# A change to a kernel

A Trainium2 kernel in raw Bass for eight cores. Each change is traced through the code before it is run; then its result is given, and at the end why.

## The inputs

From the reference program:

~~~python
kernel_name = 'mk_seq_postln_d1_jaxref_1024_76fb9e'
def setup_inputs(seed: int = 0):
    np.random.seed(seed)
    _w = jnp.asarray
    def _L0_attn_setup():
        import jax, jax.numpy as jnp
        import numpy as np
        N_HEADS = 16
        ROPE_BASE = 10000.0
        def _rope_tables(seq_len, d_head, dtype):
            inv_freq = 1.0 / ROPE_BASE ** (jnp.arange(0, d_head, 2, dtype=jnp.float32) / d_head)
            t = jnp.arange(seq_len, dtype=jnp.float32)
            freqs = t[:, None] * inv_freq[None, :]
            return (jnp.cos(freqs).astype(dtype), jnp.sin(freqs).astype(dtype))
        def _apply_rope(x, cos, sin):
            half = x.shape[-1] // 2
            x1, x2 = (x[..., :half], x[..., half:])
            return jnp.concatenate([x1 * cos - x2 * sin, x2 * cos + x1 * sin], axis=-1)
        key = jax.random.key(seed)
        k1, k2, k3 = jax.random.split(key, 3)
        d_model = 1024
        x = jax.random.normal(k1, (2, 2048, d_model), dtype=jnp.float32)
        w_qkv = jax.random.normal(k2, (d_model, 3 * d_model), dtype=jnp.float32) * d_model ** (-0.5)
        w_out = jax.random.normal(k3, (d_model, d_model), dtype=jnp.float32) * d_model ** (-0.5)
        return {'x': x, 'w_qkv': w_qkv, 'w_out': w_out}
    _L0_attn_in = _L0_attn_setup()
    def _L0_ffn_setup():
        import jax, jax.numpy as jnp
        import numpy as np
        HIDDEN = 1024
        INNER = 4096
        def _weight_quant(w):
            scale = 1.0 / jnp.clip(jnp.mean(jnp.abs(w)), 1e-05)
            wq = jnp.clip(jnp.round(w * scale), -1.0, 1.0) / scale
            return w + jax.lax.stop_gradient(wq - w)
        def _act_quant(x):
            scale = 127.0 / jnp.clip(jnp.max(jnp.abs(x), axis=-1, keepdims=True), 1e-05)
            xq = jnp.clip(jnp.round(x * scale), -128.0, 127.0) / scale
            return x + jax.lax.stop_gradient(xq - x)
        def _bitlinear(x, w):
            return jnp.einsum('bsi,oi->bso', _act_quant(x), _weight_quant(w))
        key = jax.random.key(seed)
        k0, k1, k2, k3 = jax.random.split(key, 4)
        x = jax.random.normal(k0, (4, 2048, HIDDEN), dtype=jnp.float32)
        w_gate = jax.random.normal(k1, (INNER, HIDDEN), dtype=jnp.float32) / np.sqrt(HIDDEN)
        w_up = jax.random.normal(k2, (INNER, HIDDEN), dtype=jnp.float32) / np.sqrt(HIDDEN)
        w_down = jax.random.normal(k3, (HIDDEN, INNER), dtype=jnp.float32) / np.sqrt(INNER)
        return {'x': x, 'w_gate': w_gate, 'w_up': w_up, 'w_down': w_down}
    _L0_ffn_in = _L0_ffn_setup()
    _d = {
        "L0_attn_x": _L0_attn_in["x"],
        "L0_attn_w_qkv": _L0_attn_in["w_qkv"],
        "L0_attn_w_out": _L0_attn_in["w_out"],
        "L0_ffn_w_gate": _L0_ffn_in["w_gate"],
        "L0_ffn_w_up": _L0_ffn_in["w_up"],
        "L0_ffn_w_down": _L0_ffn_in["w_down"],
    }
    _x0 = _d["L0_attn_x"]
    _d["L0_attn_x"] = jax.random.normal(jax.random.fold_in(jax.random.key(seed), 1), (8, 2048, 1024), dtype=_x0.dtype)
    del _x0
    return _d
~~~

## The kernel

This version passes the check below. Parts that the changes do not touch are left out, as marked.

~~~python
import contextlib
import numpy as np
import ml_dtypes
import concourse.bass as bass
import concourse.mybir as mybir
from concourse.bass_utils import run_bass_kernel_spmd
F32 = mybir.dt.float32
F16 = mybir.dt.float16
BF16 = mybir.dt.bfloat16
FP8 = mybir.dt.float8e4
AF = mybir.ActivationFunctionType
ALU = mybir.AluOpType
AXX = mybir.AxisListType.X
S = 2048
D = 1024
H = 16
DH = 64
NP = 8
INNER = 4096
NT = 16
NW = INNER * D
CSTAB = 25.0
UN = 2048
INV2PI = float(np.float32(1.0 / (2.0 * np.pi)))
TPI_HI = float(np.float32(2.0 * np.pi))
TPI_LO = float(np.float32(2.0 * np.pi - np.float64(np.float32(2.0 * np.pi))))
PI_CL = float(np.nextafter(np.float32(np.pi), np.float32(0.0)))
# ... lines 28 to 30 left out
CONST_VALS = [0.0, -CSTAB, 1e-5, RND16, -RND16]
NCST = 16
SB0 = 16512
SBEND = 229368
class Waits:
    def __init__(self, e):
        self.e = e
        self.passed = {}
    def fresh(self, s, v):
        if v <= self.passed.get(s.name, 0):
            return False
        self.passed[s.name] = v
        return True
    def wait_ge(self, s, v):
        if self.fresh(s, v):
            self.e.wait_ge(s, v)
    def on(self, ins, s, v):
        if self.fresh(s, v):
            ins.wait_op(s, v, "sem-ge")
        return ins
# ... lines 51 to 72 left out
    def at(self, table, k):
        return table.get(k, ())
NK = 4
NR = 7
NE = 5
NDIAG = 3
STEPS = [(c, j, kc) for c in range(NP) for j in range(4) for kc in range(4 * j + 3)]
NSTEP = len(STEPS)
NIT = NSTEP // 2 + 1
NFILL = 64 * (NP - 1)
NPRE = 15
def plan_phase1():
    P = Plan()
# ... lines 86 to 96 left out
    for c in range(7):
        if c + 2 < 8:
            k = next(k for k in range(len(rest)) if rest[k][0] != "B" or rest[k][2] < 16 - NK)
            seq += rest[:k] + [("qk", c + 2)]
            seq += rest[k:per]
# ... lines 102 to 104 left out
    def kept(u):
        return u[0] == "B" and u[2] >= 16 - NK
# ... lines 107 to 111 left out
    def top_up(i):
        if len(P.slot) < len(loads):
            P.slot.append(i)
            P.ord.append(uses[i])
            uses[i] += 1
            return [("load", len(P.slot) - 1)]
        return []
# ... lines 119 to 125 left out
    def put(table, k, v):
        table.setdefault(k, []).append(v)
    def after(n, fn):
        later.append((clock[0] + n, fn))
    def tick():
        clock[0] += 1
        due = [f for d, f in later if d <= clock[0]]
        later[:] = [(d, f) for d, f in later if d > clock[0]]
        for f in due:
            f()
        return clock[0]
    roped = set()
    def rope(c, w):
        def fin():
            put(P.rope, clock[0], (c, w))
            roped.add((c, w))
        def swap(half):
            put(P.swap, clock[0], (c, w, half))
            if half:
                after(11 if c else 5, fin)
        after(1 if c == 0 else 2, lambda: swap(0))
        after(1 if c == 0 else 3, lambda: swap(1))
    thr_due = []
    thr_done = set()
    def put_sp(jobs):
        for job in jobs:
            put(P.sp, clock[0], job)
    P.terns = []
    P.hold = {}
    def item():
        u = seq.pop(0)
        k = clock[0]
        if kept(u):
            L = P.load_of[("A", u[1], u[2])]
        else:
            L = taken[0]
# ... lines 162 to 165 left out
        if u[0] == "qk":
            after(2, lambda: put_sp(top_up(i)))
        elif u[0] == "A":
            if u[2] < 16 - NK or u[1] == 2:
                after(2, lambda: put_sp(top_up(i)))
            if u[2] == 15:
# ... lines 172 to 176 left out
            def store():
                put_sp([("tern", n)])
                put_sp(top_up(i))
# ... lines 180 to 198 left out
    got = 0.0
    rate = len(seq) / float(NSTEP - 52)
    early = {"tg": 0, "tu": 0, "wo": 0, "in": 0}
    nwo = [0]
    c = 0
    aoput = set()
    def last_pair():
# ... lines 206 to 216 left out
            def put_wo(q):
                put(P.wo, clock[0], q)
                nwo[0] += 1
                i = P.slot[P.load_of[("wo", q)]]
                if i < 4:
                    put_sp([("tu", i)])
            for q in range(4):
                after(1 + q, lambda q=q: put_wo(q))
        if early["wo"] and not early["in"] and nwo[0] == 4 and 4 * (NP - 1) in aoput:
# ... lines 226 to 238 left out
            after(n + 10, lambda: put(P.norm1b, clock[0], 1))
    for it in range(NIT):
        s = 2 * it
        pf0 = done_f
        pre = []
        pthr = []
        if s < NSTEP:
            c, j, kc = STEPS[s]
            if j == 0 and kc == 0:
                while not all((c, w) in roped for w in range(2)):
# ... lines 249 to 255 left out
        for q in (s - 2, s - 1):
            if 0 <= q < NSTEP and STEPS[q][2] == 4 * STEPS[q][1] + 2:
                n = 4 * STEPS[q][0] + STEPS[q][1]
                def norm(n=n):
                    put(P.norm, clock[0], n)
                    after(2, lambda: (put_sp([("ao", n)]), aoput.add(n)))
                lead = 4 if STEPS[q][0] < NP - 1 else 2
                if STEPS[q][2] == 4 * STEPS[q][1] + 2:
                    after(lead, norm)
        f0 = done_f
        thr = []
        if s < NSTEP:
            share += 5.4 if c == 0 else 3.56
            while done_f < NFILL and share >= 1:
# ... lines 270 to 301 left out
def build_program():
    nc = bass.Bass("TRN2", target_bir_lowering=False)
    d_x = nc.dram_tensor("x", [S, D], F32, kind="ExternalInput").ap()
    d_xu = nc.dram_tensor("xu", [8, 128, UN], F32, kind="ExternalInput").ap()
    d_wqk = nc.dram_tensor("wqk", [8, 128, UN], F32, kind="ExternalInput").ap()
    d_wv = nc.dram_tensor("wv", [4, 128, UN], F32, kind="ExternalInput").ap()
    d_wo = nc.dram_tensor("wo", [4, 128, UN], F32, kind="ExternalInput").ap()
    d_wg = nc.dram_tensor("wg", [16, 128, UN], F32, kind="ExternalInput").ap()
    d_wu = nc.dram_tensor("wu", [16, 128, UN], F32, kind="ExternalInput").ap()
    d_wd = nc.dram_tensor("wd", [16, 128, UN], F32, kind="ExternalInput").ap()
    d_cst = nc.dram_tensor("cst", [128, NCST], F32, kind="ExternalInput").ap()
    d_pos = nc.dram_tensor("pos", [128, 512], F32, kind="ExternalInput").ap()
    d_ones = nc.dram_tensor("ones", [128, 128], F32, kind="ExternalInput").ap()
    d_out = nc.dram_tensor("out", [S, D], F32, kind="ExternalOutput").ap()
    d_tern = [nc.dram_tensor(f"tern{m}", [128, 16 * UN], FP8, kind="Internal").ap()
              for m in range(2)]
    d_aor = nc.dram_tensor("aor", [NP, 128, S], BF16, kind="Internal").ap()
    d_hq = nc.dram_tensor("hqs", [NT, 128, INNER], F16, kind="Internal").ap()
    d_y1 = nc.dram_tensor("y1s", [NT, 128, D], F32, kind="Internal").ap()
    d_tab = nc.dram_tensor("tab", [3, 32, S], BF16, kind="Internal").ap()
    P = plan_phase1()
    es = contextlib.ExitStack()
    with es:
        def sem(name):
            return es.enter_context(nc.semaphore(name))
        def sems(name, n):
            return [sem(f"{name}{i}") for i in range(n)]
        place = {"n": 0}
        def at(name, off, shape, dt):
            place["n"] += 1
            size = int(np.prod(shape[1:])) * mybir.dt.size(dt)
            assert SB0 + off + size <= SBEND, (off, shape)
            t = nc.alloc_sbuf_tensor_at(f"{name}_{place['n']}", [shape[0], int(np.prod(shape[1:]))],
                                        dt, offset=SB0 + off)
            v = t[:]
            if len(shape) == 3:
                v = v.rearrange("p (a b) -> p a b", a=shape[1])
            if len(shape) == 4:
                v = v.rearrange("p (a b c) -> p a b c", a=shape[1], b=shape[2])
            return v
        K = 1024
        cst = at("cst", 0, [128, NCST], F32)
        ones = at("ones", 320, [128, 128], F32)
        part = at("part", 832, [128, 3, 16], F32)
        wsc = at("wsc", 1024, [128, 16], F32)
        tiny = at("tiny", 1088, [128, 64], F32)
        dsc = at("dsc", 64, [128, NT], F32)
        st2 = at("st2", 128, [128, 40], F32)
        st = at("st", 1344, [128, 180], F32)
        onesb = at("onesb", 2080, [128, 32], BF16)
        O = 2208
        o_xT = O
        o_V = o_xT + 32 * K
        o_QK = o_V + 32 * K
        o_cs = o_QK + 24 * K
        o_E = o_cs + 8 * K
        o_LR = o_E + 10 * K
        o_ao = o_LR + 8 * K
        o_wqk = o_ao + 2 * K
        o_swp = o_wqk + 8 * K
        o_pb = o_swp + 8 * K
        o_ring = o_pb + 16 * K
        xT = at("xT", o_xT, [128, 8, S], BF16)
        V = at("V", o_V, [128, NT, H * DH], BF16)
        QK = [[at("QK", o_QK + (2 * b + w) * 4 * K, [128, S], BF16) for w in range(2)] for b in range(3)]
        cosT = at("cosT", o_cs, [128, S], BF16)
        sinT = at("sinT", o_cs + 4 * K, [128, S], BF16)
        EZ = at("E", o_E, [128, 6, 1024], BF16)
        E = [EZ[:, i, :].rearrange("p (a b) -> p a b", a=2) for i in range(5)]
        Lb = [at("Lb", o_E + (12 + i) * K, [128, 256], F32) for i in range(2)]
        Rb = [at("Rb", o_E + (14 + i) * K, [128, 256], F32) for i in range(2)]
        ao = [at("ao", o_ao + i * K, [128, 512], BF16) for i in range(2)]
        wqk = [at("wqk", o_wqk + i * 4 * K, [128, 8, 256], BF16) for i in range(2)]
        swp = [at("swp", o_swp + i * 4 * K, [128, S], BF16) for i in range(2)]
        wv = at("wv", o_pb, [128, 8, 1024], BF16)
        cmp_ = [at("cmp", o_pb + i * 4 * K, [128, UN], FP8) for i in range(2)]
        f8o = [at("f8o", o_pb + 8 * K + i * 2 * K, [128, UN], FP8) for i in range(4)]
        ring = [at("ring", o_ring + i * 8 * K, [128, UN], F32) for i in range(NR)]
        tb = [at("tb", o_E + i * 2 * K, [128, 512], F32) for i in range(8)]
        tbb = [at("tbb", o_E + (16 + i) * K, [128, 512], BF16) for i in range(3)]
        TG = at("TG", o_xT, [128, 8, 4096], FP8)
        TD = at("TD", o_V, [128, 32, 1024], FP8)
        TU = at("TU", o_ring, [128, 8, 4096], FP8)
        wo = at("wo", o_wqk, [128, 8, 1024], BF16)
        h = at("h", o_QK, [128, 8, 512], F32)
        y2 = at("y2", o_QK + 16 * K, [128, 1024], F32)
        xqT = [at("xqT", o_cs + i * 2 * K, [128, 8, 128], BF16) for i in range(2)]
        sg = [at("sg", o_cs + 4 * K + i * K, [128, 512], BF16) for i in range(2)]
        hq = at("hq", o_E, [128, 8, 512], F16)
        hqT = at("hqT", o_LR, [128, 32, 128], BF16)
        y1 = [at("y1", o_pb + i * 4 * K, [128, 1024], F32) for i in range(2)]
        yr = [at("yr", o_pb + (2 + i) * 4 * K, [128, 1024], F32) for i in range(2)]
        o_tail = o_ring + 32 * K
        xt = [at("xt", o_tail + i * 8 * K, [128, 1024], F32) for i in range(2)]
        aot = [at("aot", o_tail + 4 * K + i * 8 * K, [128, 8, 128], BF16) for i in range(2)]
        xq = at("xq", o_tail + 6 * K, [128, 1024], F16)
        xraw = at("xraw", o_tail + 14 * K, [128, 8, 128], F16)
        hraw = at("hraw", o_tail + 16 * K, [128, 32, 128], F16)
        dstg = [at("dstg", o_tail + 16 * K, [128, UN], F32), at("dstg", o_LR, [128, UN], F32)]
        dcmp = [at("dcmp", o_QK + 16 * K + i * 2 * K, [128, UN], FP8) for i in range(2)]
        def banks(name, n=1):
            return es.enter_context(nc.psum_tensor(name, [128, n * 512], F32))[:]
        SCB = [banks(f"sc_{i}", 2) for i in range(2)]
        AV = [banks(f"av_{i}") for i in range(2)]
        SU = banks("su")
        PJ = banks("pj")
        SC = [b.rearrange("p (a b) -> p a b", a=2) for b in SCB]
        VB = [SCB[i // 2][:, (i % 2) * 512:(i % 2 + 1) * 512] for i in range(4)]
        G = [SCB[0][:, i * 512:(i + 1) * 512] for i in range(2)]
        U = [SCB[1][:, i * 512:(i + 1) * 512] for i in range(2)]
        OP = PJ
        def c_(i):
            return cst[:, i:i + 1]
        for i, v in enumerate(CONST_VALS):
            nc.const_aps.register(F32, v, c_(3 + i))
        s_cst = sem("cst_in")
        s_pos = sem("pos_in")
        s_one = sem("ones_in")
        s_ring = sems("ring_in", NR)
        s_rfree = sems("ring_taken", NR)
        s_arg = sem("sin_arg")
        s_sin = sem("sin_done")
        s_cos = sem("cos_done")
        s_tabw = sem("tab_out")
        s_tabr = sem("tab_back")
        s_init = sem("pool_init")
        s_v = sem("v_group")
        s_vc = sem("v_copied")
        s_pj = sem("proj_group")
        s_qk = sem("proj_copied")
        s_sw = sems("swap_in", 2)
        s_rope = sem("roped")
        s_sc = sem("scored")
        s_exp = sem("exped")
        s_mask = sem("masked")
        s_at = sem("attended")
        s_ln = sem("sums_read")
        s_rb = sem("inverse")
        s_ao = sem("ao_ready")
        s_aost = sems("ao_stored", 2)
        s_tern = sem("tern_unit")
        s_ts = sems("tern_stored", 4)
        s_psum = sem("abs_total")
        s_mn = sem("mean_mm")
        s_me = sem("mean_read")
        s_thr = sem("threshold")
        s_dch = sem("dve_step")
        s_ach = sem("act_step")
        s_wo = sem("wo_cast")
        s_w = sems("w_in", 8)
        s_aoin = sems("aot_in", 2)
        s_xin = sems("xt_in", 2)
        s_op = sem("op_done")
        s_opr = sem("op_read")
        s_st1 = sem("stats1")
        s_rs1 = sem("rstd1")
        s_y1 = sem("y1_ready")
        s_x1 = sem("xscale_ready")
        s_y1st = sems("y1_stored", 2)
        s_xq = sem("xq_ready")
        s_xr = sem("x_turned")
        s_xT = sem("xqT_ready")
        s_g = sem("gate_chunk")
        s_sg = sem("silu_done")
        s_u = sem("up_chunk")
        s_h = sem("h_chunk")
        s_gs = sem("gscale_ready")
        s_hs = sem("hscale_ready")
        s_hq = sem("hq_chunk")
        s_hst = sems("hq_stored", 4)
        s_hr = sems("h_turned", 4)
# ... lines 473 to 484 left out
        NV = 32
        LASTAT = NSTEP
        gmean, umean, dmean = wsc[:, 2:3], wsc[:, 6:7], wsc[:, 10:11]
        def ring_full(L):
            return s_ring[P.slot[L]], 16 * (P.ord[L] + 1)
        def ring_used(L):
            return s_rfree[P.slot[L]], P.ord[L] + 1
        def L_x(nb, hf):
            return P.load_of[("x", 2 * nb + hf)]
        def parts_of(s):
            c, j, kc = STEPS[s]
            if kc == 4 * j + 2:
                return [(kc, 256, 0), (kc + 1, 384, 256)]
            lo = max(0, kc - 4 * j) * 128
            return [(kc, lo, lo)]
        diag = [s for s in range(NSTEP) if STEPS[s][2] >= 4 * STEPS[s][1]]
        diag_no = {s: i + 1 for i, s in enumerate(diag)}
        def is_last(q):
            return STEPS[q][2] == 4 * STEPS[q][1] + 2
        def block_of(q):
            return 4 * STEPS[q][0] + STEPS[q][1]
        block_end = {block_of(q): q for q in range(NSTEP) if is_last(q)}
        def group_of(p):
            if p < 8:
                return 0, 1 - p % 2, p // 2, p % 2
            q = p - 8
            return 1 + q // 8, 1 - q % 8 // 4, q % 4, 0
        def p_rope(c, w):
            return 8 * c + (7 - w if c == 0 else 7 - 4 * w)
        def col(t, i):
            k = (t % 5) * 36 + i
            return st[:, k:k + 1]
        def cols(t, i, n):
            k = (t % 5) * 36 + i
            return st[:, k:k + n]
        def cols2(t, i, n):
            k = (t % 2) * 20 + i
            return st2[:, k:k + n]
        def half(ap, hf):
            return ap[:, hf * 512:(hf + 1) * 512]
        LAGD = 4
        block = es.enter_context(nc.Block())
        @block.tensor
        def _(e):
            sy = Waits(e)
            def proj_mm(c, w, nb, bank, kc, a, z):
                return e.matmul(bank[a:z, :], wqk[c % 2][:, kc, w * 128 + a:w * 128 + z],
                                xT[:, kc, nb * 512:(nb + 1) * 512], start=(kc == 0), stop=(kc == 7))
            def proj_first(p):
                c, w, nb, b = group_of(p)
                sy.wait_ge(*ring_used(P.load_of[("qk", c)]))
                sy.wait_ge(*ring_used(L_x(nb, 0)))
                sy.wait_ge(*ring_used(L_x(nb, 1)))
                if p == 8:
                    sy.wait_ge(s_qk, 7)
                elif p > 8:
                    sy.wait_ge(s_qk, p)
                elif p >= 2:
                    sy.wait_ge(s_qk, p - 1)
            for g in range(NV):
                if g in (0, 8, 16):
                    for p in {0: (0, 1), 8: (2, 3), 16: (4, 5, 6, 7)}[g]:
                        c, w, nb, b = group_of(p)
                        proj_first(p)
                        for kc in range(8):
                            ins = proj_mm(c, w, nb, (PJ, SU)[b], kc, 0, 128)
                        ins.then_inc(s_pj, 1)
                nb, hf, tq = g // 8, g % 8 // 4, 4 * (g // 8) + g % 4
# ... lines 553 to 560 left out
                                   wv[:, kc, hf * 512:(hf + 1) * 512], start=(kc == 0), stop=(kc == 7))
                ins.then_inc(s_v, 1)
            def scores(s):
                c, j, kc = STEPS[s]
                Q, Kt = QK[c % 3]
                sy.wait_ge(s_rope, 2 * c + 2)
                if s < 2:
                    sy.wait_ge(s_vc, 30 + 2 * s)
                else:
                    sy.wait_ge(s_exp, s - 1)
                for k, lo, a in parts_of(s):
                    for hh in range(2):
                        p0 = hh * 64
                        ins = e.matmul(SC[s % 2][:, hh, a:a + 512 - lo],
                                       Kt[p0:p0 + 64, k * 128:(k + 1) * 128],
                                       Q[p0:p0 + 64, j * 512 + lo:(j + 1) * 512], start=True, stop=True)
                ins.then_inc(s_sc, 1)
            def attend(q, what):
                c, j, kc = STEPS[q]
                n = block_of(q)
                if what == 0:
                    if q in diag_no:
                        sy.wait_ge(s_mask, diag_no[q])
                    else:
                        sy.wait_ge(s_exp, q + 1)
                    for k, _lo, _a in parts_of(q):
                        sy.wait_ge(s_vc, 8 * (k // 4) + 4 * (c // 4) + k % 4 + 1)
                    sy.wait_ge(s_init, 2)
                    if kc == 0 and n >= 2:
                        sy.wait_ge(s_ao, n - 1)
                elif kc == 0:
                    if n == 0:
                        sy.wait_ge(s_qk, 8)
                    else:
                        sy.wait_ge(s_ln, n)
                for k, lo, at_ in parts_of(q):
                    for d in (range(2) if what == 0 else (0,)):
                        for par in range(2):
                            bs = [b for b in (par, par + 2) if b * 128 >= lo]
                            for hh in range(2 if bs else 0):
                                r = 32 * (2 * par + hh)
                                out = (AV[n % 2][r:r + 32, d * 256:(d + 1) * 256] if what == 0
                                       else SU[r:r + 32, 0:256])
                                src = E[q % NE][:, hh, :]
                                if len(bs) == 2:
                                    out = out.rearrange("p (b i) -> p b i", b=2)
                                    src = src.rearrange("p (b o i) -> p b o i", b=2, o=2)[:, :, par, :]
                                else:
                                    out = out[:, 128 * (bs[0] // 2):128 * (bs[0] // 2) + 128]
                                    a = bs[0] * 128 - lo + at_
                                    src = src[:, a:a + 128]
                                if k == 0 and what == 0 and d == 0:
                                    z = q % NE
                                    out = AV[n % 2][r:r + 32, :].rearrange("p (d b i) -> p d b i", d=2, b=2)
                                    src = EZ[:, z:6:5 - z, hh * 512:(hh + 1) * 512].rearrange(
                                        "p d (b o i) -> p d b o i", b=2, o=2)[:, :, :, par, :]
                                v = (2 * c + hh) * 64 + d * 32
                                lhs = (V[:, k, v:v + 32], onesb)[what]
                                end = k == 4 * j + 2 + par and (d == 1 or what == 1)
                                ins = e.matmul(out, lhs, src, start=k == 0 and d == 0, stop=end)
                if what == 1:
                    ins.then_inc(s_at, 1)
            def fill(f):
                p, kc = 8 + f // 8, f % 8
                c, w, nb, b = group_of(p)
                if kc == 0:
                    proj_first(p)
                    sy.wait_ge(s_me, means[0])
                proj_mm(c, w, nb, PJ, kc, 0, 64)
                ins = proj_mm(c, w, nb, PJ, kc, 64, 128)
                if kc == 7:
                    ins.then_inc(s_pj, 1)
            def outproj(t, hf, cs):
                if cs[0] == 0:
                    sy.wait_ge(s_aoin[t % 2], 32 * (t // 2 + 1))
                    sy.wait_ge(s_wo, 4)
                    if t or hf:
                        sy.wait_ge(s_opr, 2 * t + hf)
                    else:
                        sy.wait_ge(s_qk, 64)
                        sy.wait_ge(s_me, 3)
                for c in cs:
                    ins = e.matmul(OP, aot[t % 2][:, c, :], wo[:, c, hf * 512:(hf + 1) * 512],
                                   start=(c == 0), stop=(c == 7))
                if cs[-1] == 7:
                    ins.then_inc(s_op, 1)
            means = [0]
            late = []
            for it in range(NIT):
                for f in range(*P.pre_fill[it]):
                    fill(f)
                s = 2 * it
                if s < NSTEP:
                    scores(s)
                    scores(s + 1)
                qs = [q for q in (s - 2, s - 1) if 0 <= q < NSTEP]
                masked = any(q in diag_no for q in qs)
                if masked:
                    for f in range(*P.fill[it]):
                        fill(f)
                for q in qs:
                    attend(q, 0)
                for q in late + qs:
                    if q != qs[-1] or STEPS[q][2]:
                        attend(q, 1)
                late = [q for q in qs[-1:] if STEPS[q][2] == 0]
                if not masked:
                    for f in range(*P.fill[it]):
                        fill(f)
                for m in P.thr[it]:
                    sy.wait_ge(s_psum, m + 1)
                    sy.wait_ge(s_one, 16)
                    sy.wait_ge(s_qk, 8 + P.fill[it][1] // 8)
                    e.matmul(PJ[:, 0:1], ones, tiny[:, m:m + 1], start=True, stop=True).then_inc(s_mn, 1)
                    means[0] = m + 1
                for k in P.slots[it]:
                    for t, hf, a in P.at(P.op, k):
                        outproj(t, hf, range(4 * a, 4 * a + 4))
            def gate_up(t, n):
                i = 8 * t + n
                for what in range(2):
                    bank, W = ((G, TG), (U, TU))[what]
                    sy.wait_ge(s_xT, t + 1)
                    sy.wait_ge(s_w[4 * what + n // 2], 16)
                    if i < 2:
                        sy.wait_ge(s_exp, NSTEP - 1 + what)
                    elif what == 0:
                        sy.wait_ge(s_sg, i - 1)
                    else:
                        sy.wait_ge(s_h, i - 1)
                    for kc in range(8):
                        ins = e.matmul(bank[n % 2], xqT[t % 2][:, kc, :], W[:, n, kc * 512:(kc + 1) * 512],
                                       start=(kc == 0), stop=(kc == 7))
                    ins.then_inc((s_g, s_u)[what], 1)
            def down(t, dst, last):
                order = [(kc, hf) for kc in range(32) for hf in range(2)]
                if last:
                    order = [(kc, hf) for hf in range(2) for kc in range(32)]
                for kc, hf in order:
                    if kc == 0:
                        if t == 0:
                            sy.wait_ge(s_ao, 32)
                        elif t < NT - LAGD:
                            sy.wait_ge(s_ev, 2 * (t - 1) + hf + 1)
                        elif t == NT - LAGD:
                            sy.wait_ge(s_sg, 8 * NT)
                        else:
# ... lines 708 to 714 left out
                    if kc % 8 == 7 and hf == 1:
                        ins.then_inc(s_dn, 1)
                    elif kc == 31:
                        ins.then_inc(s_dh, 1)
            for t in range(NT + LAGD):
# ... lines 720 to 732 left out
        def _(e):
# ... lines 734 to 736 left out
            on(e.activation(tbb[0], tb[7], AF.Sin), s_arg, 1).then_inc(s_sin, 1)
            e.activation(tbb[1], tb[7], AF.Sin, scale=-1.0).then_inc(s_sin, 1)
            e.activation(tb[1], tb[7], AF.Sin, scale=0.5).then_inc(s_sin, 1)
            def cast(dst, L):
                on(e.activation(dst, ring[P.slot[L]].rearrange("p (a b) -> p a b", a=dst.shape[1]), AF.Copy),
                   *ring_full(L)).then_inc(s_rfree[P.slot[L]], 1)
# ... lines 743 to 746 left out
            def proj_copy(p):
                c, w, nb, b = group_of(p)
                if c >= 3:
                    sy.wait_ge(s_sc, 36 * (c - 2))
                on(e.activation(QK[c % 3][w][:, nb * 512:(nb + 1) * 512], (PJ, SU)[b], AF.Copy),
                   s_pj, p + 1).then_inc(s_qk, 1)
            for g in range(NV):
                if g in (0, 8, 16):
                    for p in {0: (0, 1), 8: (2, 3), 16: (4, 5, 6, 7)}[g]:
                        proj_copy(p)
                hf, tq = g % 8 // 4, 4 * (g // 8) + g % 4
                on(e.activation(V[:, tq, hf * 512:(hf + 1) * 512], VB[g % 4], AF.Copy),
                   s_v, g + 1).then_inc(s_vc, 1)
            def rstd_early(t):
                step[0] += 1
                on(e.activation(col(t, 14), col(t, 13), AF.Ln, bias=1e-5), s_st1, t + 1).then_inc(s_ach, 1)
                on(e.activation(col(t, 15), col(t, 14), AF.Exp, scale=-0.5), s_ach, step[0]).then_inc(s_rs1, 1)
            def xquant(t):
                if t == 0:
                    sy.wait_ge(s_wo, 4)
                else:
                    sy.wait_ge(s_xr, 16 * t)
                on(e.activation(xq, y1[t % 2], AF.Identity, bias=RND16, scale=col(t, 18)),
                   s_x1, t + 1).then_inc(s_xq, 1)
            for it in range(NIT):
                for f in range(*P.pre_fill[it]):
                    if f % 8 == 7:
                        proj_copy(8 + f // 8)
                for s in (2 * it, 2 * it + 1):
                    if s >= NSTEP:
                        continue
                    if s == 0:
                        sy.wait_ge(s_tabw, 192)
                    ps = parts_of(s)
                    a, z = ps[0][2], ps[-1][2] + 512 - ps[-1][1]
                    on(e.activation(E[s % NE][:, :, a:z], SC[s % 2][:, :, a:z], AF.Exp, bias=-CSTAB, scale=0.125),
                       s_sc, s + 1).then_inc(s_exp, 1)
                for q in (2 * it - 2, 2 * it - 1):
                    if 0 <= q < NSTEP and is_last(q):
                        n = block_of(q)
                        on(e.activation(Lb[n % 2], SU[:, 0:256], AF.Ln), s_at, q + 1).then_inc(s_ln, 1)
                        if n >= 2:
                            sy.wait_ge(s_ao, n - 1)
                        on(e.activation(Rb[n % 2], Lb[n % 2], AF.Exp, scale=-1.0), s_ln, n + 1).then_inc(s_rb, 1)
                for f in range(*P.fill[it]):
                    if f % 8 == 7:
                        proj_copy(8 + f // 8)
                for k in P.slots[it] + (P.tail if it == NIT - 1 else []):
                    for t in P.at(P.norm1a, k):
                        rstd_early(t)
                    for t in P.at(P.norm1b, k):
                        xquant(t)
            def silu(t, n):
                i = 8 * t + n
                sy.wait_ge(s_gs, t + 1)
                if i >= 2:
                    sy.wait_ge(s_h, i - 1)
                on(e.activation(sg[n % 2], G[n % 2], AF.Silu, scale=col(t, 19)), s_g, i + 1).then_inc(s_sg, 1)
            def hquant(t, gs):
                for g in gs:
                    for n in (2 * g, 2 * g + 1):
                        sy.wait_ge(s_hs, t + 1)
                        if t:
                            sy.wait_ge(s_hst[g], 16 * t)
                        e.activation(hq[:, n, :], h[:, n, :], AF.Identity, bias=RND16,
                                     scale=col(t, 32)).then_inc(s_hq, 1)
            def root1(t):
                on(e.activation(col(t, 14), col(t, 13), AF.Sqrt, bias=1e-5), s_st1, t + 1).then_inc(s_rs1, 1)
            def root2(t):
                on(e.activation(cols2(t, 14, 1), cols2(t, 13, 1), AF.Sqrt, bias=1e-5),
                   s_st2, t + 1).then_inc(s_rt2, 1)
            for t in range(NT + LAGD):
                td = t - LAGD
                if t < NT:
                    for n in range(8):
                        if 0 < t <= LAGD and n in (1, 2, 3):
                            hquant(t - 1, [n])
# ... lines 824 to 837 left out
        def _(e):
# ... lines 839 to 841 left out
            def link(ins):
                ch[0] += 1
                return ins.then_inc(s_dch, 1)
            def chained(ins):
                return on(ins, s_dch, ch[0])
# ... lines 847 to 857 left out
            def cast(dst, L):
                on(e.tensor_copy(dst, ring[P.slot[L]].rearrange("p (a b) -> p a b", a=dst.shape[1])),
                   *ring_full(L)).then_inc(s_rfree[P.slot[L]], 1)
# ... lines 861 to 889 left out
                tern_no[0] += 1
                sy.wait_ge(s_thr, m + 1)
                sy.wait_ge(s_v, NV)
                if x >= 2:
                    sy.wait_ge(s_tern, x - 1)
                on(e.tensor_scalar(cmp_[x % 2], ring[i], wsc[:, m * 4:m * 4 + 1], F8_STEP, ALU.mult, ALU.min,
                                   saturate=False), *ring_full(L)).then_inc(s_rfree[i], 1)
                if x >= 4:
                    sy.wait_ge(s_ts[x % 4], 16 * (x // 4))
                on(e.tensor_scalar(f8o[x % 4], cmp_[x % 2], -F8_STEP, 1.0 / F8_STEP, ALU.max, ALU.mult,
                                   saturate=False), *ring_used(L)).then_inc(s_tern, 1)
            def threshold(m):
                on(e.tensor_reduce(tiny[:, m:m + 1], part[:, m, :], AXX, ALU.add), *lastsum[m]).then_inc(s_psum, 1)
                on(e.tensor_scalar(wsc[:, m * 4 + 2:m * 4 + 3], PJ[:, 0:1], 1.0 / NW, 1e-5, ALU.mult, ALU.max),
                   s_mn, m + 1).then_inc(s_me, 1)
                link(on(e.reciprocal(tiny[:, 8 + m:9 + m], wsc[:, m * 4 + 2:m * 4 + 3]), s_me, m + 1))
                chained(e.tensor_scalar(wsc[:, m * 4:m * 4 + 1], tiny[:, 8 + m:9 + m], F8_STEP, None,
                                        ALU.mult)).then_inc(s_thr, 1)
            def rope(c, w):
                X, W = QK[c % 3][w], swp[w]
                sy.wait_ge(s_tabr, 128)
                on(e.tensor_tensor(W, W, sinT, ALU.mult), s_sw[w], 64 * (c + 1))
                link(e.tensor_tensor(X, X, cosT, ALU.mult))
                chained(e.tensor_tensor(X, X, W, ALU.add)).then_inc(s_rope, 1)
            def norm(n):
                p = n % 2
                if n < 2:
                    sy.wait_ge(s_tabw, 192)
                else:
                    sy.wait_ge(s_aost[p], 16 * (n // 2))
                on(e.tensor_tensor(ao[p].rearrange("p (d q) -> p d q", d=2),
                                   AV[p].rearrange("p (d q) -> p d q", d=2),
                                   Rb[p].unsqueeze(1).broadcast_to([128, 2, 256]), ALU.mult),
                   s_rb, n + 1).then_inc(s_ao, 1)
            def put_wo(q):
                L = P.load_of[("wo", q)]
                sy.wait_ge(s_pj, 64)
                sy.wait_ge(s_rope, 16)
                on(e.tensor_copy(wo[:, 2 * q:2 * q + 2, :], ring[P.slot[L]].rearrange("p (a b) -> p a b", a=2)),
                   *ring_full(L)).then_inc(s_wo, 1)
            def opadd(t, hf):
                y = half(y1[t % 2], hf)
                sy.wait_ge(s_xin[t % 2], 16 * (t // 2 + 1))
                if t < 2:
                    sy.wait_ge(s_tern, 32)
                else:
                    sy.wait_ge(s_y1st[t % 2], 16 * (t // 2))
                    sy.wait_ge(s_xq, t - 1)
                on(e.tensor_tensor(y, OP, half(xt[t % 2], hf), ALU.add), s_op, 2 * t + hf + 1).then_inc(s_opr, 1)
                link(on(e.bn_stats(cols(t, 6 * hf, 6), y), s_opr, 2 * t + hf + 1))
                if hf == 1:
                    chained(e.bn_aggr(cols(t, 12, 2), cols(t, 0, 12))).then_inc(s_st1, 1)
            def scale1(t):
                y = y1[t % 2]
                on(e.tensor_scalar(y, y, col(t, 12), col(t, 15), ALU.subtract, ALU.mult),
                   *((s_rs1, t + 1) if t < 2 else (s_dch, inverse_at[t]))).then_inc(s_y1, 1)
                link(on(e.tensor_reduce(col(t, 16), y, AXX, ALU.max, apply_absolute_value=True), s_y1, t + 1))
                link(chained(e.tensor_scalar(col(t, 17), col(t, 16), 1e-5, 1.0 / 127.0, ALU.max, ALU.mult)))
                chained(e.reciprocal(col(t, 18), col(t, 17))).then_inc(s_x1, 1)
                e.tensor_tensor(col(t, 19), col(t, 17), gmean, ALU.mult)
                e.tensor_tensor(col(t, 20), col(t, 17), umean, ALU.mult).then_inc(s_gs, 1)
            def rstd(t):
                link(on(e.reciprocal(col(t, 15), col(t, 14)), s_rs1, t + 1))
                inverse_at[t] = ch[0]
            def xconv(t):
                if t >= 2:
                    sy.wait_ge(s_u, 8 * (t - 1))
                on(e.tensor_scalar(xqT[t % 2].rearrange("p a b -> p (a b)"), xraw.rearrange("p a b -> p (a b)"),
                                   -RND16, None, ALU.add), s_xr, 16 * (t + 1)).then_inc(s_xT, 1)
            def run_slot(k):
                for c, w in P.at(P.rope, k):
                    rope(c, w)
                for n in P.at(P.norm, k):
                    norm(n)
                for q in P.at(P.wo, k):
                    put_wo(q)
                for t, hf, a in P.at(P.op, k):
                    if a == 1:
                        opadd(t, hf)
                for t in P.at(P.norm1a, k):
                    scale1(t)
                for t in P.at(P.xconv, k):
                    xconv(t)
                for u, L in P.at(P.bg, k):
                    unit(u, L)
            for k in range(1, NV + 1):
                run_slot(k)
            for it in range(NIT):
                for m in P.thr[it]:
                    threshold(m)
                for k in P.slots[it]:
                    run_slot(k)
            for k in P.tail:
                run_slot(k)
            def dunit(i, first):
                k = i % 2
                if first:
                    if i >= 2:
                        sy.wait_ge(s_td, i - 1)
                    on(e.tensor_scalar(dcmp[k], dstg[k], wsc[:, 8:9], F8_STEP, ALU.mult, ALU.min, saturate=False),
                       s_ds[k], 16 * (i // 2 + 1)).then_inc(s_dc, 1)
                else:
                    sy.wait_ge(s_at, NSTEP)
                    on(e.tensor_scalar(TD[:, 2 * i:2 * i + 2, :].rearrange("p a b -> p (a b)"), dcmp[k],
                                       -F8_STEP, 1.0 / F8_STEP, ALU.max, ALU.mult, saturate=False),
                       s_dc, i + 1).then_inc(s_td, 1)
            def hchunk(t, n):
                i = 8 * t + n
                sy.wait_ge(s_sg, i + 1)
                if t:
                    sy.wait_ge(s_hq, 8 * (t - 1) + n + 1)
                on(e.tensor_tensor(h[:, n, :], U[n % 2], sg[n % 2], ALU.mult), s_u, i + 1).then_inc(s_h, 1)
                link(on(e.tensor_reduce(col(t, 21 + n), h[:, n, :], AXX, ALU.max, apply_absolute_value=True),
                        s_h, i + 1))
            def hscale(t):
                link(chained(e.tensor_reduce(col(t, 29), cols(t, 21, 8), AXX, ALU.max)))
                sy.wait_ge(s_gs, t + 1)
                link(chained(e.tensor_scalar(col(t, 30), col(t, 29), col(t, 20), 1e-5, ALU.mult, ALU.max)))
                link(chained(e.reciprocal(col(t, 31), col(t, 30))))
                chained(e.tensor_scalar(col(t, 32), col(t, 31), col(t, 20), 127.0, ALU.mult,
                                        ALU.mult)).then_inc(s_hs, 1)
                link(e.tensor_scalar(dsc[:, t:t + 1], col(t, 30), dmean, 1.0 / 127.0, ALU.mult, ALU.mult))
            def hconv(t, g):
                if t:
                    sy.wait_ge(s_dn, 4 * (t - 1) + g + 1)
                on(e.tensor_scalar(hqT[:, g * 8:(g + 1) * 8, :].rearrange("p a b -> p (a b)"),
                                   hraw[:, g * 8:(g + 1) * 8, :].rearrange("p a b -> p (a b)"), -RND16, None,
                                   ALU.add), s_hr[g], 16 * (t + 1)).then_inc(s_hT, 1)
            def evac(t, src):
                sy.wait_ge(s_yr[t % 2], 16 * (t // 2 + 1))
                if t:
                    sy.wait_ge(s_ot, 32 * t)
                for hf in range(2):
                    on(e.scalar_tensor_tensor(half(y2, hf), src[hf], dsc[:, t:t + 1], half(yr[t % 2], hf),
                                              ALU.mult, ALU.add),
                       *((s_dh, t + 1) if hf == 0 else (s_dn, 4 * t + 4))).then_inc(s_ev, 1)
                    link(on(e.bn_stats(cols2(t, 6 * hf, 6), half(y2, hf)), s_ev, 2 * t + hf + 1))
                chained(e.bn_aggr(cols2(t, 12, 2), cols2(t, 0, 12))).then_inc(s_st2, 1)
            def norm2(t):
                link(on(e.reciprocal(cols2(t, 15, 1), cols2(t, 14, 1)), s_rt2, t + 1))
                for hf in range(2):
                    chained(e.tensor_scalar(half(y2, hf), half(y2, hf), cols2(t, 12, 1), cols2(t, 15, 1),
                                            ALU.subtract, ALU.mult)).then_inc(s_o, 1)
# ... lines 1033 to 1066 left out
        def _(e):
# ... lines 1068 to 1079 left out
            def swap(c, w, hh):
                sy.wait_ge(s_qk, p_rope(c, w) + 1)
                if c:
                    sy.wait_ge(s_rope, 2 * (c - 1) + 2 - w)
                for b in (2 * hh, 2 * hh + 1):
                    o = b ^ 1
                    e.dma_start(out=swp[w][b * 32:(b + 1) * 32, :],
                                in_=QK[c % 3][w][o * 32:(o + 1) * 32, :]).then_inc(s_sw[w], 16)
# ... lines 1088 to 1091 left out
            e.memset(EZ[:, 5, :], 0.0).then_inc(s_init, 1)
            for it in range(NIT):
                for s in (2 * it, 2 * it + 1):
                    if s not in diag_no:
                        continue
                    lo = parts_of(s)[0][1]
                    if is_last(s):
                        tri = E[s % NE].rearrange("p a (b q) -> p a b q", q=256)[:, :, :, 0:128]
                        pat = [[0, 2], [0, 2], [1, 128]]
# ... lines 1101 to 1103 left out
                    on(e.affine_select(tri, tri, pat, ALU.is_ge, 0.0, base=0, channel_multiplier=-1),
                       s_exp, s + 1).then_inc(s_mask, 1)
                for k in P.slots[it]:
                    for c, w, hh in P.at(P.swap, k):
                        swap(c, w, hh)
        @block.sync
        def _(e):
# ... lines 1111 to 1114 left out
            def load(L):
                i = P.slot[L]
                u = P.loads[L]
                src = {"qk": d_wqk, "x": d_xu, "v": d_wv, "wo": d_wo}.get(u[0])
                src = src[u[1]] if u[0] != "A" and u[0] != "B" else (d_wg, d_wu, d_wd)[u[1]][u[2]]
                if P.ord[L]:
                    sy.wait_ge(s_rfree[i], P.ord[L])
                e.dma_start(out=ring[i], in_=src).then_inc(s_ring[i], 16)
            def tern(x):
                m, n = P.terns[x]
                sy.wait_ge(s_tern, x + 1)
                e.dma_start(out=d_tern[m][:, n * UN:(n + 1) * UN], in_=f8o[x % 4]).then_inc(s_ts[x % 4], 16)
            def store_ao(n):
                c, j = n // 4, n % 4
                sy.wait_ge(s_ao, n + 1)
                e.dma_start(out=d_aor[c][:, j * 512:(j + 1) * 512], in_=ao[n % 2]).then_inc(s_aost[n % 2], 16)
            def load_w(m, q):
# ... lines 1132 to 1135 left out
                else:
                    L = max(x for x in range(len(P.slot)) if P.slot[x] == q)
# ... lines 1138 to 1144 left out
            def load_tile(t):
                p = t % 2
                r, q0 = 64 * (t % 2), t // 4 * 512 + t % 4 // 2 * 128
                if t < 2:
                    sy.wait_ge(s_wo, 4)
                    for i in (4, 5, 6):
                        L = max(x for x in range(len(P.slot)) if P.slot[x] == i)
# ... lines 1152 to 1164 left out
            def store_y1(t):
                sy.wait_ge(s_y1, t + 1)
                e.dma_start(out=d_y1[t], in_=y1[t % 2]).then_inc(s_y1st[t % 2], 16)
            def turn_x(t):
                sy.wait_ge(s_xq, t + 1)
                if t:
                    sy.wait_ge(s_xT, t)
                e.dma_start_transpose(out=xraw, in_=xq).then_inc(s_xr, 16)
            def run_slot(k):
                for job in P.at(P.sp, k):
                    if job[0] == "load":
                        load(job[1])
                    elif job[0] == "tern":
                        tern(job[1])
                    elif job[0] == "ao":
                        store_ao(job[1])
                    elif job[0] == "tg":
                        load_w(0, job[1])
                    elif job[0] == "tu":
                        load_w(1, job[1])
                    elif job[0] == "tile":
                        load_tile(job[1])
                for t, hf, a in P.at(P.op, k):
                    if (hf, a) == (1, 1):
                        load_tile(t + 2)
                for t in P.at(P.norm1a, k):
                    store_y1(t)
                for t in P.at(P.norm1b, k):
                    turn_x(t)
            for _kind, L in P.sp_pro:
                load(L)
            for k in range(1, NV + 1):
                run_slot(k)
            for it in range(NIT):
                for k in P.slots[it]:
                    run_slot(k)
            for k in P.tail:
                run_slot(k)
            def dload(i):
                if i >= 2:
                    sy.wait_ge(s_dc, i - 1)
                elif i == 1:
                    sy.wait_ge(s_ao, 32)
                else:
                    sy.wait_ge(s_wo, 4)
                e.dma_start(out=dstg[i % 2], in_=d_wd[i]).then_inc(s_ds[i % 2], 16)
            def store_hq(t, g):
                sy.wait_ge(s_hq, 8 * t + 2 * g + 2)
                e.dma_start(out=d_hq[t][:, g * 1024:(g + 1) * 1024],
                            in_=hq[:, 2 * g:2 * g + 2, :].rearrange("p a b -> p (a b)")).then_inc(s_hst[g], 16)
            def turn_h(t, g):
                sy.wait_ge(s_hst[g], 16 * (t + 1))
                if t:
                    sy.wait_ge(s_hT, 4 * (t - 1) + g + 1)
                else:
                    sy.wait_ge(s_dc, 15)
                e.dma_start_transpose(out=hraw[:, g * 8:(g + 1) * 8, :],
                                      in_=d_hq[t][:, g * 1024:(g + 1) * 1024]).then_inc(s_hr[g], 16)
            def load_yr(t):
                sy.wait_ge(s_y1st[t % 2], 16 * (t // 2 + 1))
                if t >= 2:
                    sy.wait_ge(s_ev, 2 * (t - 2) + 2)
                e.dma_start(out=yr[t % 2], in_=d_y1[t]).then_inc(s_yr[t % 2], 16)
            def store_out(t):
                for hf in range(2):
                    sy.wait_ge(s_o, 2 * t + hf + 1)
                    e.dma_start(out=d_out[t * 128:(t + 1) * 128, hf * 512:(hf + 1) * 512],
                                in_=half(y2, hf)).then_inc(s_ot, 16)
# ... lines 1233 to 1271 left out
def _units(w, cols):
    kk, nn = w.shape
    per = UN // cols
    a = w.reshape(kk // 128 // per, per, 128, nn // cols, cols)
    a = a.transpose(3, 0, 2, 1, 4).reshape(-1, 128, UN)
    return np.ascontiguousarray(a)
def kernel(L0_attn_x, L0_attn_w_qkv, L0_attn_w_out, L0_ffn_w_gate, L0_ffn_w_up,
# ... lines 1279 to 1295 left out
    fr = np.tile(if64, 4)
# ... lines 1297 to 1316 left out
~~~

## The check

Each version is built for the chip and then run in the instruction-level simulator with its race detector on. The run must end, and the outputs must be finite and agree with the reference within bounds. A version can fail by a data race, a semaphore race, a deadlock, NaN or inf, wrong values, a read of memory that it has not written, or a refusal by the build. The simulator fills memory that was never written with NaN and refuses most reads of bytes that still belong to an earlier tile. The race detector takes semaphore waits and drains, with what follows from them, as order. Queue order serves between TensorE's matmuls and transposes, except in the row-tile case below; on another engine it does not order a compute instruction's write after an earlier compute instruction's read, whatever the distance. It also counts as data races, when nothing orders them, two engines on one PSUM bank and 32-partition quadrant, reads included; two matmuls from different row tiles of one tiling mode into one bank and quadrant; and two Pool instructions in which different Q7 cores both read or both write the same 16 partitions, the cores being counted from each operand's start partition. A wait on an engine's compute instruction covers its earlier compute instructions. Most reads of SBUF or PSUM bytes last written under another tensor's name are refused, padding included.

## Change 1, to the kernel above

~~~diff
--- before.py
+++ after.py
@@ -405,6 +405,7 @@
         AV = [banks(f"av_{i}") for i in range(2)]
         SU = banks("su")
         PJ = banks("pj")
+        SUH = [SU[:, i * 256:(i + 1) * 256] for i in range(2)]
         SC = [b.rearrange("p (a b) -> p a b", a=2) for b in SCB]
         VB = [SCB[i // 2][:, (i % 2) * 512:(i % 2 + 1) * 512] for i in range(4)]
         G = [SCB[0][:, i * 512:(i + 1) * 512] for i in range(2)]
@@ -591,8 +592,8 @@
                 elif kc == 0:
                     if n == 0:
                         sy.wait_ge(s_qk, 8)
-                    else:
-                        sy.wait_ge(s_ln, n)
+                    elif n >= 2:
+                        sy.wait_ge(s_ln, n - 1)
                 for k, lo, at_ in parts_of(q):
                     for d in (range(2) if what == 0 else (0,)):
                         for par in range(2):
@@ -600,7 +601,7 @@
                             for hh in range(2 if bs else 0):
                                 r = 32 * (2 * par + hh)
                                 out = (AV[n % 2][r:r + 32, d * 256:(d + 1) * 256] if what == 0
-                                       else SU[r:r + 32, 0:256])
+                                       else SUH[n % 2][r:r + 32, :])
                                 src = E[q % NE][:, hh, :]
                                 if len(bs) == 2:
                                     out = out.rearrange("p (b i) -> p b i", b=2)
@@ -645,7 +646,6 @@
                 if cs[-1] == 7:
                     ins.then_inc(s_op, 1)
             means = [0]
-            late = []
             for it in range(NIT):
                 for f in range(*P.pre_fill[it]):
                     fill(f)
@@ -660,10 +660,8 @@
                         fill(f)
                 for q in qs:
                     attend(q, 0)
-                for q in late + qs:
-                    if q != qs[-1] or STEPS[q][2]:
-                        attend(q, 1)
-                late = [q for q in qs[-1:] if STEPS[q][2] == 0]
+                for q in qs:
+                    attend(q, 1)
                 if not masked:
                     for f in range(*P.fill[it]):
                         fill(f)
@@ -784,7 +782,7 @@
                 for q in (2 * it - 2, 2 * it - 1):
                     if 0 <= q < NSTEP and is_last(q):
                         n = block_of(q)
-                        on(e.activation(Lb[n % 2], SU[:, 0:256], AF.Ln), s_at, q + 1).then_inc(s_ln, 1)
+                        on(e.activation(Lb[n % 2], SUH[n % 2], AF.Ln), s_at, q + 1).then_inc(s_ln, 1)
                         if n >= 2:
                             sy.wait_ge(s_ao, n - 1)
                         on(e.activation(Rb[n % 2], Lb[n % 2], AF.Exp, scale=-1.0), s_ln, n + 1).then_inc(s_rb, 1)
~~~

### Trace

**Step 1. The hunks in order.**
- Hunk 1 adds `SUH`, two 256-column views of the one bank `SU` (`banks("su")`, 512 fp32 columns, one 2 KiB bank).
- Hunk 2 alters the wait before a block's first sums matmul: `s_ln >= n` for n ≥ 1 becomes `s_ln >= n - 1` for n ≥ 2. Block 1 has no wait left there.
- Hunk 3 changes the output of the sums matmuls from `SU[r:r+32, 0:256]` to `SUH[n % 2][r:r+32, :]`.
- Hunk 4 removes the initial `late = []`.
- Hunk 5 removes the deferral of a block's first sums to the next iteration. Each q of the pair now gets `attend(q, 1)` at once.
- Hunk 6 changes the ScalarE read of the sums to `SUH[n % 2]`.

**Step 2. The views and shapes.** `SUH[0]` is columns 0 to 255 and `SUH[1]` is 256 to 511, so 2 x 256 x 4 B = 2048 B, exactly one bank. With `len(bs) == 2`, out `[32, 256]` becomes `p (b i)` with b=2, i=128, as before. With one b, the slice is `128*(bs[0]//2)` for 128 columns, inside 256. `Lb[n % 2]` is `[128, 256]`, matching the ScalarE source. All operands are legal: TensorE writes PSUM in fp32, and ScalarE reads PSUM. No memory is allocated.

**Step 3. Accumulation bits.** Does block n's `start=k == 0 and d == 0` damage the other half? The Trainium skill's PSUM page says that a first matmul clears the written-bits of the whole bank on the quadrants written, but not the data. Block n's first sums matmul therefore clears the bits of block n-1's half. At that point block n-1's sums are all issued: its last q comes before q+1 in `for q in qs`, and TensorE matmuls complete in program order. No later accumulation into the n-1 half follows until block n+1 begins with its own `start`. Within block n, each quadrant r has a single k == 0 matmul when two b's remain, which covers all 256 columns of that half. The columns that a later matmul touches therefore have set bits. Values are unharmed by the bits.

**Step 4. Reuse of one half.** Does block n overwrite the half that block n-2 still needs? The line `sy.wait_ge(s_ln, n - 1)` requires n-1 increments, that is blocks 0 to n-2 read. For n=2 it requires 1, block 0 read. For n=31 it requires 30, blocks 0 to 29. Byte overlap within one half is closed by this wait.

**Step 5. Counts and the progress of the waits.** `s_at` is incremented by each `attend(q, 1)`, now in strict q order with one per step. The ScalarE wait `s_at >= q + 1` therefore still means that step q's sums are complete. `LASTAT = NSTEP` and `sy.wait_ge(s_at, NSTEP)` still match, since nothing is deferred past the last pair. Could the earlier issue deadlock? The new wait asks for less than the old one. For q+1 in the same iteration it needs `s_ln` n-1, where Ln of block n-2 belongs to an earlier iteration: every block has at least 3 steps (3, 7, 11, 15). ScalarE reaches it without anything from the current sums. No cycle appears from these lines.

**Step 6. The bank, first trips.** STEPS starts with c=0, j=0, kc=0,1,2 as steps 0, 1, 2, and then block 1 begins at step 3 with kc=0. `is_last(2)` is true. Iteration it=2 has s=4 and qs = [2, 3].

TensorE in it=2, in order:
- `scores(4)` waits `s_exp >= 3`; `scores(5)` waits `s_exp >= 4`, so exps 0 to 3 are done.
- `attend(2, 0)` waits for the mask of step 2. `attend(3, 0)` waits for a mask if step 3 is diagonal; j=1, kc=0 is not, so it waits `s_exp >= 4`. Block n=1 has no `s_ao` wait.
- `attend(2, 1)` writes `SUH[0]` and raises `s_at` to 3.
- `attend(3, 1)` has kc == 0 and n = 1, so neither branch waits. It writes `SUH[1]` in quadrants r = 0, 32, 64, 96.

ScalarE in it=2: exp 4, exp 5, then for q=2 `on(e.activation(Lb[0], SUH[0], AF.Ln), s_at, 3)`, which reads 128 partitions of bank `SU`.

Is anything ordering this Ln against `attend(3, 1)`? Ln starts once `s_at` is 3, which is the moment when TensorE goes straight on to `attend(3, 1)`. For TensorE to be after Ln it would need `s_ln >= 1`, `s_rb`, `s_ao`, or an exp issued after Ln. The next exps are 6 and 7, in it=3. The waits TensorE has made reach exps 0 to 3 only. Masks of earlier steps derive from earlier exps, too.

In the other direction, Ln waits only for step 2's sums, `s_at >= 3`, and not for step 3's.

**Step 7. Could fills order it?** `fill` has waits on `s_qk`, and `proj_copy` for `P.fill[it]` follows Ln on ScalarE. In it=2, qs contains step 2, which is diagonal (kc=2 ≥ 0), so `masked` is true. The fills come before the attends. A fill there that waited on a copy issued after this Ln would wait on a copy standing behind `s_at >= 3`, which TensorE has yet to raise; that would stop the run. So no such wait can stand there in a run that proceeds. There is no fill between `attend(2, 1)` and `attend(3, 1)`. The fill table cannot separate the two accesses.

**Step 8. What the pair amounts to.** Ln by ScalarE reads bank `SU`, all four quadrants, columns 0 to 255. TensorE writes the same bank, all four quadrants, columns 256 to 511. The Trainium skill's PSUM page states that two engines on one bank and quadrant collide even at disjoint columns, and that the guard must be by bank and quadrant rather than address. The check counts such a pair as a data race. The halves separate bytes, not banks.

**Step 9. Middle and last trips.** Block 1 is steps 3 to 9, last q=9 = 2·5-1 with it=5. Block 2 starts at step 10, attended in it=6. Before it, `scores(12)` and `scores(13)` wait `s_exp` 11 and 12, so exps through 11. Ln of block 1 follows exps 10 and 11 on ScalarE in it=5, so these waits stop just before it. The block-2 wait is `s_ln >= 1`, block 0 only. Without help from a fill's `s_qk` this pair is unordered too.

At the end, block 31 waits `s_ln >= 30`, one short of block 30's read. After the last block, `down` waits `s_ao >= 32`, which follows all Ln reads. The banks passed as `dst` are in left-out lines.

**Step 10. Removed text.** The old `s_ln >= n` made every block's first sums follow the previous Ln, and `late` kept that wait off TensorE's path for a step at the end of a pair. Both are gone together. No remaining line uses `late`.

**Step 11. Weighing.** Shapes, bits, counts and progress hold, and values would agree if accesses were only compared by bytes. The fault met first is at it=2, on every schedule, since no wait connects Ln of block 0 with `attend(3, 1)`. The forecast is a report of a PSUM bank conflict on `SU` between the ScalarE read of one half and the TensorE write of the other.

Verdict before the run: it fails with a data race (chance of passing: 4 in 100).

### Result

The version failed with a data race.

~~~text
PsumBankConflict: PSUM bank conflict (core 0): Activation READ(su) and the earlier PE WRITE(su) both use PSUM bank 6, partitions 0-31, and nothing orders them: the earlier instruction is PE instruction #417 and engine Activation is only synchronized with PE instructions through #416.
Prior Instruction I-606 :  PE Matmult out=[dt.float32@su_set+256:[[512, 32], [1, 256]]] in=[dt.bfloat16@E_20_62_set+3072:[[6144, 128], [256, 2], [1, 128]], dt.bfloat16@onesb_9_51_set:[[32, 128], [1, 32]]] start_tensor_calc=True stop_tensor_calc=False tile_size=(128, 32) tile_position=(0, 0) 
Current Instruction I-10028 : ACT Activation wait:S[attended]>=3 out=[dt.float32@Lb_21_63_set:[[256, 128], [1, 256]]] in=[dt.float32@su_set:[[512, 128], [1, 256]], 0, 1, 0] func=ActivationFunctionType.Ln  update:S[sums_read]++1
~~~

## Why change 1 failed

Another version passed the same check. Against the failing version (the hunks that bear on the fault; 6 others are left out):

~~~diff
--- before.py
+++ after.py
@@ -405,7 +404,6 @@
         AV = [banks(f"av_{i}") for i in range(2)]
         SU = banks("su")
         PJ = banks("pj")
-        SUH = [SU[:, i * 256:(i + 1) * 256] for i in range(2)]
         SC = [b.rearrange("p (a b) -> p a b", a=2) for b in SCB]
         VB = [SCB[i // 2][:, (i % 2) * 512:(i % 2 + 1) * 512] for i in range(4)]
         G = [SCB[0][:, i * 512:(i + 1) * 512] for i in range(2)]
@@ -592,8 +589,8 @@
                 elif kc == 0:
                     if n == 0:
                         sy.wait_ge(s_qk, 8)
-                    elif n >= 2:
-                        sy.wait_ge(s_ln, n - 1)
+                    else:
+                        sy.wait_ge(s_ln, n)
                 for k, lo, at_ in parts_of(q):
                     for d in (range(2) if what == 0 else (0,)):
                         for par in range(2):
@@ -601,7 +598,7 @@
                             for hh in range(2 if bs else 0):
                                 r = 32 * (2 * par + hh)
                                 out = (AV[n % 2][r:r + 32, d * 256:(d + 1) * 256] if what == 0
-                                       else SUH[n % 2][r:r + 32, :])
+                                       else SU[r:r + 32, 0:256])
                                 src = E[q % NE][:, hh, :]
                                 if len(bs) == 2:
                                     out = out.rearrange("p (b i) -> p b i", b=2)
@@ -779,13 +779,6 @@
                     a, z = ps[0][2], ps[-1][2] + 512 - ps[-1][1]
                     on(e.activation(E[s % NE][:, :, a:z], SC[s % 2][:, :, a:z], AF.Exp, bias=-CSTAB, scale=0.125),
                        s_sc, s + 1).then_inc(s_exp, 1)
-                for q in (2 * it - 2, 2 * it - 1):
-                    if 0 <= q < NSTEP and is_last(q):
-                        n = block_of(q)
-                        on(e.activation(Lb[n % 2], SUH[n % 2], AF.Ln), s_at, q + 1).then_inc(s_ln, 1)
-                        if n >= 2:
-                            sy.wait_ge(s_ao, n - 1)
-                        on(e.activation(Rb[n % 2], Lb[n % 2], AF.Exp, scale=-1.0), s_ln, n + 1).then_inc(s_rb, 1)
                 for f in range(*P.fill[it]):
                     if f % 8 == 7:
                         proj_copy(8 + f // 8)
@@ -918,7 +911,11 @@
                 on(e.tensor_tensor(ao[p].rearrange("p (d q) -> p d q", d=2),
                                    AV[p].rearrange("p (d q) -> p d q", d=2),
                                    Rb[p].unsqueeze(1).broadcast_to([128, 2, 256]), ALU.mult),
-                   s_rb, n + 1).then_inc(s_ao, 1)
+                   s_ln, n + 1).then_inc(s_ao, 1)
+            def inverse(n):
+                if n >= 2:
+                    sy.wait_ge(s_ao, n - 1)
+                on(e.reciprocal(Rb[n % 2], SU[:, 0:256]), s_at, block_end[n] + 1).then_inc(s_ln, 1)
             def put_wo(q):
                 L = P.load_of[("wo", q)]
                 sy.wait_ge(s_pj, 64)
~~~

`SUH` splits `SU` by columns, but it is one PSUM bank, and `elif n >= 2: sy.wait_ge(s_ln, n - 1)` leaves block 1 with no wait. In it=2, `attend(2, 1)` raises `s_at` to 3 and TensorE goes straight to `attend(3, 1)`, whose first matmul, I-606 (PE #417, `su_set+256`, partitions 0-31), writes the second half. ScalarE's Ln, I-10028, waits only for `attended>=3`, which covers PE through #416, while it reads columns 0 to 255 on 128 partitions. Neither waits for the other.

The deciding rule is in the PSUM page and the message alike: two engines conflict by bank and 32-partition quadrant, even at disjoint columns.

The repair restores `else: sy.wait_ge(s_ln, n)` and `SU[r:r + 32, 0:256]`. `s_ln` is now raised by VectorE's `e.reciprocal(Rb[n % 2], SU[:, 0:256])`, which waits `block_end[n] + 1`. Block n's write therefore follows the read of block n-1. That is a cure, since the order is real; changing the reader's engine alone would not have been. In the kernel before the change, `s_ln >= n` protected the same Ln.

A chip would be harmed when the two accesses overlap: the page measured `PSUM_COLLISION` for a TensorE write against a ScalarE read, at disjoint columns too, and found that colliding reads mostly return wrong data. This kernel was not run on a chip.

The trace in hindsight. The cause was reached rightly. Step 6 decided it: exps 0 to 3 are the only exps that TensorE's waits reach, `attend(3, 1)` has no wait, and Ln starts at `s_at` 3. Step 8 supplied the bank rule. The message confirms both: #416 covered, #417 not, bank 6.



Step 7 settles it=2 by argument, without the left-out fill table, and the message agrees. Step 9's later pair, block 1's Ln against block 2's first sums, stays conditional on that table and was not reported. The passing version lacks it, because block 2 waits `s_ln >= 2`.

To carry over. When a change splits one PSUM bank into column halves to loosen a wait between TensorE and the engine that reads the sums, check that each write into either half still waits for the other engine's read of that bank and quadrant.
